# Rotation pipeline: the Vector engine's per-batch copies of the applied product (ps_y to Y) are rescheduled among the closure steps

A Trainium2 kernel in raw Bass, reviewed for correctness before it was run.

## The reference

~~~python
import numpy as np
import jax
import jax.numpy as jnp
def _softmax(x, axis=-1):
    return jax.nn.softmax(x, axis=axis)
def _gelu(x):
    return jax.nn.gelu(x, approximate=True)
def _silu(x):
    return jax.nn.silu(x)
def _sigmoid(x):
    return jax.nn.sigmoid(x)
def _layernorm(x, axis=-1, eps=1e-05):
    m = jnp.mean(x, axis=axis, keepdims=True)
    v = jnp.var(x, axis=axis, keepdims=True)
    return (x - m) / jnp.sqrt(v + eps)
def _scatter_add(tgt, idx, src, axis=0):
    return tgt.at[idx].add(src)
def _segment_sum(src, seg, n):
    return jax.ops.segment_sum(src, seg, n)
kernel_name = 'mk_gnn_resnorm_d4_gnn_r32_4c6b42'
def setup_inputs(seed: int=0):
    np.random.seed(seed)
    _w = jnp.asarray
    def _rec_inputs():
        import jax
        import jax.numpy as jnp
        _gk = jax.random.key(seed)
        x = -0.0006008 + 1.001 * jax.random.normal(jax.random.fold_in(_gk, 1), (3125, 256), jnp.float32)
        src = jax.random.randint(jax.random.fold_in(_gk, 2), (50000,), 0, 3125, jnp.int32)
        dst = jax.random.randint(jax.random.fold_in(_gk, 3), (50000,), 0, 3125, jnp.int32)
        _o = jnp.argsort(dst, stable=True)
        src = src[_o]
        dst = dst[_o]
        edge_type_3 = jax.random.randint(jax.random.fold_in(_gk, 14), (50000,), 0, 3, jnp.int32)
        edge_weight = 0.00540447 + 1.00226 * jax.random.normal(jax.random.fold_in(_gk, 15), (50000,), jnp.float32)
        return (x, src, dst, edge_type_3, edge_weight)
    x, src, dst, edge_type_3, edge_weight = _rec_inputs()
    def _L0_gnn_setup():
        import jax, jax.numpy as jnp
        import numpy as np
        N_NODES = 10000
        N_EDGES = 10000
        D_IN = 256
        D_OUT = 256
        MAX_NORM = 0.95
        def _expmap0(u):
            un = jnp.linalg.norm(u, axis=-1, keepdims=True)
            un_c = jnp.maximum(un, 1e-15)
            return jnp.tanh(un_c) * u / un_c
        key = jax.random.key(seed)
        ks = jax.random.split(key, 7)
        x = jax.random.normal(ks[0], (N_NODES, D_IN), dtype=jnp.float32)
        edge_index = jax.random.randint(ks[1], (2, N_EDGES), 0, N_NODES, dtype=jnp.int64)
        W = jax.random.normal(ks[2], (D_OUT, D_IN), dtype=jnp.float32) * (1.0 / np.sqrt(D_IN))
        b = jax.random.normal(ks[3], (D_OUT,), dtype=jnp.float32) * 0.02
        mag_w = jax.random.normal(ks[4], (1, D_IN), dtype=jnp.float32) * 0.02
        mag_b = jax.random.normal(ks[5], (1,), dtype=jnp.float32) * 0.02
        attn_w = jax.random.normal(ks[6], (1, 2 * D_OUT), dtype=jnp.float32) * (1.0 / np.sqrt(2 * D_OUT))
        return {'x': x, 'edge_index': edge_index, 'W': W, 'b': b, 'mag_w': mag_w, 'mag_b': mag_b, 'attn_w': attn_w}
    _L0_gnn_all = _L0_gnn_setup()
    _L0_gnn_in = {k: v for k, v in _L0_gnn_all.items() if k in ('W', 'b', 'mag_w', 'mag_b', 'attn_w')}
    del _L0_gnn_all
    def _L1_gnn_setup():
        import jax, jax.numpy as jnp
        import numpy as np
        H = 4
        DH = 64
        HID = 256
        EPS = 1e-05
        N_NODES = 625
        N_EDGES = 10000
        N_LAYERS = 3
        def _layer_norm(x, g, b):
            mu = jnp.mean(x, axis=-1, keepdims=True)
            var = jnp.mean((x - mu) ** 2, axis=-1, keepdims=True)
            return (x - mu) * jax.lax.rsqrt(var + EPS) * g + b
        def _message_passing(h, src, tgt, et, Wq, bq, Wk, bk, Wv, bv, Ee, Wo, bo, n_nodes):
            Q = (h @ Wq.T + bq).reshape(-1, H, DH)
            K = (h @ Wk.T + bk).reshape(-1, H, DH)
            V = (h @ Wv.T + bv).reshape(-1, H, DH)
            scores = jnp.einsum('ehd,egd->ehg', Q[src], K[tgt]) / jnp.sqrt(jnp.float32(DH))
            attn = jax.nn.softmax(scores, axis=-1)
            msg = jnp.einsum('ehg,egd->ehd', attn, V[tgt]).reshape(-1, HID)
            msg = msg + Ee[et]
            proj = msg @ Wo.T + bo
            return jax.ops.segment_sum(proj, src, num_segments=n_nodes)
        key = jax.random.key(seed)
        ks = jax.random.split(key, 16)
        def w(k, shape, s=0.05):
            return jax.random.normal(k, shape, jnp.float32) * s
        return {'x': jax.random.normal(ks[0], (N_NODES, HID), jnp.float32), 'edges': jax.random.randint(ks[1], (N_EDGES, 2), 0, N_NODES), 'edge_types': jax.random.randint(ks[2], (N_EDGES,), 0, 3), 'Win': w(ks[3], (HID, HID)), 'b_in': jnp.zeros((HID,), jnp.float32), 'Wq': w(ks[4], (N_LAYERS, HID, HID)), 'bq': jnp.zeros((N_LAYERS, HID), jnp.float32), 'Wk': w(ks[5], (N_LAYERS, HID, HID)), 'bk': jnp.zeros((N_LAYERS, HID), jnp.float32), 'Wv': w(ks[6], (N_LAYERS, HID, HID)), 'bv': jnp.zeros((N_LAYERS, HID), jnp.float32), 'Eemb': w(ks[7], (N_LAYERS, 3, HID)), 'Wo': w(ks[8], (N_LAYERS, HID, HID)), 'bo': jnp.zeros((N_LAYERS, HID), jnp.float32), 'ln_g': jnp.ones((N_LAYERS, HID), jnp.float32), 'ln_b': jnp.zeros((N_LAYERS, HID), jnp.float32), 'W1': w(ks[9], (HID, HID)), 'b1': jnp.zeros((HID,), jnp.float32), 'W2': w(ks[10], (HID, HID)), 'b2': jnp.zeros((HID,), jnp.float32)}
    _L1_gnn_all = _L1_gnn_setup()
    _L1_gnn_in = {k: v for k, v in _L1_gnn_all.items() if k in ('Win', 'b_in', 'Wq', 'bq', 'Wk', 'bk', 'Wv', 'bv', 'Eemb', 'Wo', 'bo', 'ln_g', 'ln_b', 'W1', 'b1', 'W2', 'b2')}
    del _L1_gnn_all
    def _L2_gnn_setup():
        import jax, jax.numpy as jnp
        import numpy as np
        N_NODES = 30000
        N_EDGES = 15000
        IN_DIM = 256
        OUT_DIM = 256
        HEADS = 8
        HEAD_DIM = OUT_DIM // HEADS
        NEG_SLOPE = 0.2
        LN_EPS = 1e-05
        key = jax.random.key(seed)
        ks = jax.random.split(key, 8)
        x = jax.random.normal(ks[0], (N_NODES, IN_DIM), dtype=jnp.float32)
        edge_index = jax.random.randint(ks[1], (2, N_EDGES), 0, N_NODES, dtype=jnp.int64)
        glorot = 1.0 / np.sqrt(IN_DIM)
        W = jax.random.normal(ks[2], (IN_DIM, HEADS * HEAD_DIM), dtype=jnp.float32) * glorot
        att_src = jax.random.normal(ks[3], (HEADS, HEAD_DIM), dtype=jnp.float32) * (1.0 / np.sqrt(HEAD_DIM))
        att_dst = jax.random.normal(ks[4], (HEADS, HEAD_DIM), dtype=jnp.float32) * (1.0 / np.sqrt(HEAD_DIM))
        bias = jnp.zeros((OUT_DIM,), dtype=jnp.float32)
        gamma = jnp.ones((OUT_DIM,), dtype=jnp.float32)
        beta = jnp.zeros((OUT_DIM,), dtype=jnp.float32)
        return {'x': x, 'edge_index': edge_index, 'W': W, 'att_src': att_src, 'att_dst': att_dst, 'bias': bias, 'gamma': gamma, 'beta': beta}
    _L2_gnn_all = _L2_gnn_setup()
    _L2_gnn_in = {k: v for k, v in _L2_gnn_all.items() if k in ('W', 'att_src', 'att_dst', 'bias', 'gamma', 'beta')}
    del _L2_gnn_all
    def _L3_gnn_setup():
        import jax, jax.numpy as jnp
        import numpy as np
        from itertools import combinations
        NDIM = 256
        BATCH = 2048
        def _build_mat(rots, idx_i, idx_j, ndim):
            def step(mat, t):
                i, j, theta = t
                c = jnp.cos(theta)
                s = jnp.sin(theta)
                ri = mat[i]
                rj = mat[j]
                mat = mat.at[i].set(c * ri - s * rj)
                mat = mat.at[j].set(s * ri + c * rj)
                return (mat, None)
            mat0 = jnp.eye(ndim, dtype=rots.dtype)
            mat, _ = jax.lax.scan(step, mat0, (idx_i, idx_j, rots))
            return mat.T
        key = jax.random.key(seed)
        k1, k2 = jax.random.split(key)
        pairs = np.array(list(combinations(range(NDIM), 2)), dtype=np.int32)
        return {'x': jax.random.normal(k1, (BATCH, NDIM), dtype=jnp.float32), 'rots': jax.random.normal(k2, (pairs.shape[0],), dtype=jnp.float32), 'idx_i': jnp.asarray(pairs[:, 0]), 'idx_j': jnp.asarray(pairs[:, 1])}
    _L3_gnn_all = _L3_gnn_setup()
    _L3_gnn_in = {k: v for k, v in _L3_gnn_all.items() if k in ()}
    del _L3_gnn_all
    return {'x': x, 'src': src, 'dst': dst, 'edge_type_3': edge_type_3, 'edge_weight': edge_weight, 'L0_gnn_W': _L0_gnn_in['W'], 'L0_gnn_b': _L0_gnn_in['b'], 'L0_gnn_mag_w': _L0_gnn_in['mag_w'], 'L0_gnn_mag_b': _L0_gnn_in['mag_b'], 'L0_gnn_attn_w': _L0_gnn_in['attn_w'], 'L1_gnn_Win': _L1_gnn_in['Win'], 'L1_gnn_b_in': _L1_gnn_in['b_in'], 'L1_gnn_Wq': _L1_gnn_in['Wq'], 'L1_gnn_bq': _L1_gnn_in['bq'], 'L1_gnn_Wk': _L1_gnn_in['Wk'], 'L1_gnn_bk': _L1_gnn_in['bk'], 'L1_gnn_Wv': _L1_gnn_in['Wv'], 'L1_gnn_bv': _L1_gnn_in['bv'], 'L1_gnn_Eemb': _L1_gnn_in['Eemb'], 'L1_gnn_Wo': _L1_gnn_in['Wo'], 'L1_gnn_bo': _L1_gnn_in['bo'], 'L1_gnn_ln_g': _L1_gnn_in['ln_g'], 'L1_gnn_ln_b': _L1_gnn_in['ln_b'], 'L1_gnn_W1': _L1_gnn_in['W1'], 'L1_gnn_b1': _L1_gnn_in['b1'], 'L1_gnn_W2': _L1_gnn_in['W2'], 'L1_gnn_b2': _L1_gnn_in['b2'], 'L2_gnn_W': _L2_gnn_in['W'], 'L2_gnn_att_src': _L2_gnn_in['att_src'], 'L2_gnn_att_dst': _L2_gnn_in['att_dst'], 'L2_gnn_bias': _L2_gnn_in['bias'], 'L2_gnn_gamma': _L2_gnn_in['gamma'], 'L2_gnn_beta': _L2_gnn_in['beta']}
def reference(x, src, dst, edge_type_3, edge_weight, L0_gnn_W, L0_gnn_b, L0_gnn_mag_w, L0_gnn_mag_b, L0_gnn_attn_w, L1_gnn_Win, L1_gnn_b_in, L1_gnn_Wq, L1_gnn_bq, L1_gnn_Wk, L1_gnn_bk, L1_gnn_Wv, L1_gnn_bv, L1_gnn_Eemb, L1_gnn_Wo, L1_gnn_bo, L1_gnn_ln_g, L1_gnn_ln_b, L1_gnn_W1, L1_gnn_b1, L1_gnn_W2, L1_gnn_b2, L2_gnn_W, L2_gnn_att_src, L2_gnn_att_dst, L2_gnn_bias, L2_gnn_gamma, L2_gnn_beta):
    import jax
    import jax.numpy as jnp
    def _L0_gnn_ref(x, edge_index, W, b, mag_w, mag_b, attn_w):
        import jax, jax.numpy as jnp
        import numpy as np
        N_NODES = 10000
        N_EDGES = 10000
        D_IN = 256
        D_OUT = 256
        MAX_NORM = 0.95
        def _expmap0(u):
            un = jnp.linalg.norm(u, axis=-1, keepdims=True)
            un_c = jnp.maximum(un, 1e-15)
            return jnp.tanh(un_c) * u / un_c
        N = x.shape[0]
        F_out = W.shape[0]
        h_raw = x @ W.T + b
        h_dir = h_raw / jnp.maximum(jnp.linalg.norm(h_raw, axis=-1, keepdims=True), 1e-12)
        h_mag = jax.nn.sigmoid(x @ mag_w.T + mag_b) * 1.5
        h = h_dir * h_mag
        src, tgt = (edge_index[0], edge_index[1])
        h_src = h[src]
        h_tgt = h[tgt]
        a_s, a_t = (attn_w[0, :F_out], attn_w[0, F_out:])
        scores = h_src @ a_s + h_tgt @ a_t
        mx = jnp.maximum(jax.ops.segment_max(scores, tgt, num_segments=N), -1000000000.0)
        ex = jnp.exp(scores - mx[tgt])
        se = jax.ops.segment_sum(ex, tgt, num_segments=N)
        attn_weights = ex / (se[tgt] + 1e-10)
        agg = jax.ops.segment_sum(h_src * attn_weights[:, None], tgt, num_segments=N)
        h_combined = h + agg
        h_poincare = _expmap0(h_combined)
        norms = jnp.linalg.norm(h_poincare, axis=1, keepdims=True)
        return jnp.where(norms > MAX_NORM, h_poincare * (MAX_NORM / (norms + 1e-08)), h_poincare)
    def _L1_gnn_ref(x, edges, edge_types, Win, b_in, Wq, bq, Wk, bk, Wv, bv, Eemb, Wo, bo, ln_g, ln_b, W1, b1, W2, b2):
        import jax, jax.numpy as jnp
        import numpy as np
        H = 4
        DH = 64
        HID = 256
        EPS = 1e-05
        N_NODES = 625
        N_EDGES = 10000
        N_LAYERS = 3
        def _layer_norm(x, g, b):
            mu = jnp.mean(x, axis=-1, keepdims=True)
            var = jnp.mean((x - mu) ** 2, axis=-1, keepdims=True)
            return (x - mu) * jax.lax.rsqrt(var + EPS) * g + b
        def _message_passing(h, src, tgt, et, Wq, bq, Wk, bk, Wv, bv, Ee, Wo, bo, n_nodes):
            Q = (h @ Wq.T + bq).reshape(-1, H, DH)
            K = (h @ Wk.T + bk).reshape(-1, H, DH)
            V = (h @ Wv.T + bv).reshape(-1, H, DH)
            scores = jnp.einsum('ehd,egd->ehg', Q[src], K[tgt]) / jnp.sqrt(jnp.float32(DH))
            attn = jax.nn.softmax(scores, axis=-1)
            msg = jnp.einsum('ehg,egd->ehd', attn, V[tgt]).reshape(-1, HID)
            msg = msg + Ee[et]
            proj = msg @ Wo.T + bo
            return jax.ops.segment_sum(proj, src, num_segments=n_nodes)
        n_nodes = x.shape[0]
        src, tgt = (edges[:, 0], edges[:, 1])
        hidden = x @ Win.T + b_in
        for l in range(N_LAYERS):
            m = _message_passing(hidden, src, tgt, edge_types, Wq[l], bq[l], Wk[l], bk[l], Wv[l], bv[l], Eemb[l], Wo[l], bo[l], n_nodes)
            hidden = jax.nn.relu(_layer_norm(hidden + m, ln_g[l], ln_b[l]))
        adjustment = jax.nn.relu(hidden @ W1.T + b1) @ W2.T + b2
        return x + adjustment
    def _L2_gnn_ref(x, edge_index, W, att_src, att_dst, bias, gamma, beta):
        import jax, jax.numpy as jnp
        import numpy as np
        N_NODES = 30000
        N_EDGES = 15000
        IN_DIM = 256
        OUT_DIM = 256
        HEADS = 8
        HEAD_DIM = OUT_DIM // HEADS
        NEG_SLOPE = 0.2
        LN_EPS = 1e-05
        N = x.shape[0]
        h = (x @ W).reshape(N, HEADS, HEAD_DIM)
        loops = jnp.arange(N, dtype=edge_index.dtype)
        ei = jnp.concatenate([edge_index, jnp.stack([loops, loops])], axis=1)
        src, dst = (ei[0], ei[1])
        a_src = jnp.einsum('nhd,hd->nh', h, att_src)
        a_dst = jnp.einsum('nhd,hd->nh', h, att_dst)
        e = a_src[src] + a_dst[dst]
        e = jnp.where(e > 0, e, NEG_SLOPE * e)
        m = jax.ops.segment_max(e, dst, num_segments=N)
        ex = jnp.exp(e - m[dst])
        denom = jax.ops.segment_sum(ex, dst, num_segments=N)
        alpha = ex / denom[dst]
        out = jax.ops.segment_sum(h[src] * alpha[:, :, None], dst, num_segments=N)
        out = out.reshape(N, OUT_DIM) + bias
        mu = jnp.mean(out, axis=-1, keepdims=True)
        var = jnp.var(out, axis=-1, keepdims=True)
        out = (out - mu) * jax.lax.rsqrt(var + LN_EPS)
        return out * gamma + beta
    def _L3_gnn_ref(x, rots, idx_i, idx_j):
        import jax, jax.numpy as jnp
        import numpy as np
        from itertools import combinations
        NDIM = 256
        BATCH = 2048
        def _build_mat(rots, idx_i, idx_j, ndim):
            def step(mat, t):
                i, j, theta = t
                c = jnp.cos(theta)
                s = jnp.sin(theta)
                ri = mat[i]
                rj = mat[j]
                mat = mat.at[i].set(c * ri - s * rj)
                mat = mat.at[j].set(s * ri + c * rj)
                return (mat, None)
            mat0 = jnp.eye(ndim, dtype=rots.dtype)
            mat, _ = jax.lax.scan(step, mat0, (idx_i, idx_j, rots))
            return mat.T
        m = _build_mat(rots, idx_i, idx_j, x.shape[-1])
        return x @ m
    edge_index = jnp.stack([src, dst])
    edge_index_t = jnp.stack([src, dst], axis=1)
    x = _layernorm(x + _L0_gnn_ref(x, edge_index, L0_gnn_W, L0_gnn_b, L0_gnn_mag_w, L0_gnn_mag_b, L0_gnn_attn_w), axis=-1)
    x = _layernorm(x + _L1_gnn_ref(x, edge_index_t, edge_type_3, L1_gnn_Win, L1_gnn_b_in, L1_gnn_Wq, L1_gnn_bq, L1_gnn_Wk, L1_gnn_bk, L1_gnn_Wv, L1_gnn_bv, L1_gnn_Eemb, L1_gnn_Wo, L1_gnn_bo, L1_gnn_ln_g, L1_gnn_ln_b, L1_gnn_W1, L1_gnn_b1, L1_gnn_W2, L1_gnn_b2), axis=-1)
    x = _layernorm(x + _L2_gnn_ref(x, edge_index, L2_gnn_W, L2_gnn_att_src, L2_gnn_att_dst, L2_gnn_bias, L2_gnn_gamma, L2_gnn_beta), axis=-1)
    x = _layernorm(x + _L3_gnn_ref(x, edge_weight, src, dst), axis=-1)
    return x
_drawn_inputs = setup_inputs
def setup_inputs(seed=0):
    import zlib
    import numpy as np
    out = dict(_drawn_inputs(seed))
    spreads = {'L1_gnn_b_in': (0.0, 0.1),
     'L1_gnn_bq': (0.0, 0.293),
     'L1_gnn_bk': (0.0, 0.347),
     'L1_gnn_bv': (0.0, 0.1),
     'L1_gnn_bo': (0.0, 0.1),
     'L1_gnn_ln_g': (1.0, 0.2),
     'L1_gnn_ln_b': (0.0, 0.1),
     'L1_gnn_b1': (0.0, 0.1),
     'L1_gnn_b2': (0.0, 0.1),
     'L2_gnn_bias': (0.0, 0.1),
     'L2_gnn_gamma': (1.0, 0.2),
     'L2_gnn_beta': (0.0, 0.1)}
    factors = {'L0_gnn_b': 8.0, 'L0_gnn_mag_w': 8.0, 'L0_gnn_attn_w': 57.281}
    for name, (base, spread) in spreads.items():
        noise = np.random.default_rng([zlib.crc32(name.encode()), seed]).standard_normal(out[name].shape)
        drawn = base * np.exp(spread * noise) if base else spread * noise
        out[name] = jnp.asarray(drawn.astype(out[name].dtype))
    for name, factor in factors.items():
        out[name] = (out[name] * factor).astype(out[name].dtype)
    return out
~~~

## The kernel before

This version passed the check below.

Parts that the change does not touch are left out, as marked.

~~~python
from contextlib import ExitStack, contextmanager
import concourse.bass as bass
from concourse import mybir
ALU = mybir.AluOpType
ACT = mybir.ActivationFunctionType
AX = mybir.AxisListType
F32 = mybir.dt.float32
BF16 = mybir.dt.bfloat16
I32 = mybir.dt.int32
P = 128
N, D, E = 3125, 256, 50000
NT = -(-N // P)
NP = NT * P
LASTN = N - (NT - 1) * P
RT = 392
BT = 4
KEYPAD = NP - 1
LO = 64
NBS = 16
SB = NP // NBS
TS = 592
QB = 4
NQ = TS // QB
NBD = 32
DB = NP // NBD
TD = 496
GT = 16
RING, ROWS, LAG = 11, 8, 6
HROW, SPLITS = D + 12, 3
FAR = float(2 ** 100)
BIG = 1e38
HEADS1, DH1, TYPES = 4, 64, 3
HEADS2 = 8
LN_EPS = 1e-5
CS = 64
HS, HL = CS // 2, 5
CB = 4
NCB = RT * P // (CS * CB)
TWO_PI = 6.283185307179586
PI2_A, PI2_B = 6.28125, 0.0019353071795864769
ROUND = 12582912.0
@contextmanager
def phase(nc, tag, names, gathers=()):
    with ExitStack() as ctx:
        sems = {n: ctx.enter_context(nc.semaphore(f"{tag}_{n}")) for n in names.split()}
# ... lines 46 to 203 left out
def sort_tables(nc, K, tag, T, W, rec, oth, kl, trow, pairs, mtab=None, ohtab=None):
    TG, NQ, FULL = -(-T // P), T // QB, T // P
    with ExitStack() as ctx:
        def sb(name, shape, dt=F32):
            return ctx.enter_context(nc.sbuf_tensor(f"{tag}_{name}", shape, dt))
# ... lines 209 to 213 left out
        ps_k = [ctx.enter_context(nc.psum_tensor(f"{tag}_psk{g}", [P, P], F32)) for g in range(TG)]
# ... lines 215 to 288 left out
def type_counts(nc, K, cnttab):
    NH, W3, NB, full = NP // LO, TYPES * LO, RT // BT, [P, RT]
    with ExitStack() as ctx:
        def sb(name, shape, dt=F32):
            return ctx.enter_context(nc.sbuf_tensor(f"tc_{name}", shape, dt))
# ... lines 294 to 297 left out
        ps_h = ctx.enter_context(nc.psum_tensor("tc_psh", [P, 512], F32))
# ... lines 299 to 327 left out
                        pe.wait_ge(s["hot"], i * 4 + par * 2 + 2)
                        for u in range(BT):
                            mm = pe.matmul(ps_h[0:NH, 0:W3], oh_hi[:, par, u, :], oh_lo[:, par, u, :],
                                           start=False, stop=True, skip_group_check=True)
                        mm.then_inc(s["cnt"], 1)
            @block.sync
            def _(sp):
                sp.wait_ge(s["hist"], 1)
                sp.dma_start(cnttab.rearrange("t (h l) -> h t l", l=LO),
                             hist[:, :].rearrange("h (t l) -> h t l", t=TYPES)).then_inc(s["st"], 16)
                sp.wait_ge(s["st"], 16)
def rotation_place(dve, K, B, s):
    rec, none, place, act_f, a, b, c, half_pi, tot, nbi, nbf, placei, batches = (B[n] for n in "rec none place act_f a b c half_pi tot nbi nbf placei batches".split())
    link = linker(dve, s["chain"])
    link(dve.memset(half_pi[:, :], TWO_PI / 4))
    link(dve.memset(none[:, :, 0:2], float(KEYPAD)))
    link(dve.memset(none[:, :, 2:4], 0.0))
    link(dve.tensor_scalar(a[:, :], K["raw_w"][:, :], 1.0 / TWO_PI, ROUND, ALU.mult, ALU.add))
    link(dve.tensor_scalar(a[:, :], a[:, :], ROUND, None, ALU.subtract))
    link(dve.scalar_tensor_tensor(out=b[:, :], in0=a[:, :], scalar=-PI2_A, in1=K["raw_w"][:, :],
                                  op0=ALU.mult, op1=ALU.add))
    link(dve.scalar_tensor_tensor(out=a[:, :], in0=a[:, :], scalar=-PI2_B, in1=b[:, :],
                                  op0=ALU.mult, op1=ALU.add))
    link(dve.tensor_scalar(a[:, :], a[:, :], -TWO_PI / 2, TWO_PI / 2, ALU.max, ALU.min))
    dve.scalar_tensor_tensor(out=c[:, :], in0=a[:, :], scalar=-1.0, in1=a[:, :], op0=ALU.mult,
                             op1=ALU.max).then_inc(s["sin"], 2)
    link(dve.tensor_copy(rec[:, :, 0], K["raw_src"][:, :]))
    link(dve.tensor_copy(rec[:, :, 1], K["raw_dst"][:, :]))
    dve.memset(tot[:, 1:2], 1.0).then_inc(s["pads"], 1)
    dve.wait_ge(s["sins"], 2)
    link(dve.scalar_tensor_tensor(out=rec[:, :, 2], in0=b[:, :], scalar=-2.0, in1=b[:, :],
                                  op0=ALU.mult, op1=ALU.mult))
    link(dve.scalar_tensor_tensor(out=rec[:, :, 3], in0=b[:, :], scalar=2.0, in1=c[:, :],
                                  op0=ALU.mult, op1=ALU.mult))
    link(dve.tensor_tensor(a[:, :], rec[:, :, 0], rec[:, :, 1], ALU.min))
    link(dve.tensor_scalar(act_f[:, :], a[:, :], float(D), None, ALU.is_lt))
    link(dve.memset(b[:, :], 1.0))
    link(dve.tensor_tensor_scan(place[:, :], b[:, :], act_f[:, :], 0.0, ALU.mult, ALU.add))
    dve.tensor_copy(tot[:, 0:1], place[:, RT - 1:RT]).then_inc(s["pads"], 1)
    dve.wait_ge(s["mm"], 1)
    link(dve.tensor_scalar(place[:, :], place[:, :], B["ps_y"][:, 0:1], -1.0 - 2.0 * P * RT, ALU.add, ALU.add))
    link(dve.tensor_tensor(place[:, :], place[:, :], act_f[:, :], ALU.mult))
    link(dve.tensor_scalar(place[:, :], place[:, :], 2.0 * P * RT, None, ALU.add))
    dve.tensor_copy(placei[:, :], place[:, :]).then_inc(s["placed"], 1)
    link(dve.tensor_scalar(nbi[:, 0:1], B["ps_y"][0:1, 1:2], float(2 * CS * CB - 1), None, ALU.add))
    link(dve.tensor_scalar(nbi[:, 1:2], nbi[:, 0:1], (2 * CS * CB).bit_length() - 1, None, ALU.logical_shift_right))
    link(dve.tensor_copy(nbf[:, 0:1], nbi[:, 1:2]))
    link(dve.tensor_scalar(nbf[:, 1:2], nbf[:, 0:1], 1.0, None, ALU.max))
    link(dve.tensor_copy(batches[:, :], nbf[:, 1:2]))
    dve.sem_inc(s["nb"], 1)
def rotation_angles(act, K, B, s):
    a, b, c, half_pi = (B[n] for n in "a b c half_pi".split())
    act.wait_ge(s["sin"], 1)
    act.activation(b[:, :], a[:, :], ACT.Sin, scale=0.5).then_inc(s["sins"], 1)
    act.wait_ge(s["sin"], 2)
    act.activation(c[:, :], c[:, :], ACT.Sin, bias=half_pi[:, 0:1], scale=-0.5).then_inc(s["sins"], 1)
def rotation_count(pe, K, B, s):
    tot, ps_y = (B[n] for n in "tot ps_y".split())
    pe.wait_ge(s["pads"], 2)
    pe.matmul(ps_y[:, 0:1], K["later"][:, :], tot[:, 0:1], start=True, stop=True, skip_group_check=True)
    pe.matmul(ps_y[:, 1:2], K["ones"][:, :], tot[:, 0:1], start=True, stop=True,
              skip_group_check=True).then_inc(s["mm"], 1)
def rotation_blank(sp, K, B, s):
    none, c, steps = (B[n] for n in "none c steps".split())
    sp.wait_ge(s["pads"], 1)
    for half in range(2):
        sp.dma_start(steps[0:P * RT].rearrange("(p h j) c -> p h (j c)", p=P, h=2)[:, half, :],
                     none[:, :, :].rearrange("p j c -> p (j c)")).then_inc(s["padst"], 16)
    sp.dma_start(steps[P * RT:P * RT + CS * CB].rearrange("(p j) c -> p (j c)", p=P),
                 none[:, 0:CS * CB // P, :].rearrange("p j c -> p (j c)")).then_inc(s["padst"], 16)
def rotation_masks(dve, K, B, s):
    ki, kc, kf, kcf, mask, maskT, rc, Y, M = (B[n] for n in "ki kc kf kcf mask maskT rc Y M".split())
    link = linker(dve, s["chain2"])
    dve.wait_ge(s["iota"], 2)
    link(dve.tensor_scalar(kc[:, 1:2], kc[:, 0:1], HS - 1, None, ALU.bitwise_and))
    for v in range(HL):
        link(dve.tensor_scalar(ki[:, 1, :], ki[:, 0, :], HS - 1, v, ALU.bitwise_and, ALU.logical_shift_right))
        link(dve.tensor_copy(kf[:, :], ki[:, 1, :]))
        link(dve.tensor_scalar(kc[:, 2:3], kc[:, 1:2], v, None, ALU.logical_shift_right))
        link(dve.tensor_scalar(kc[:, 3:4], kc[:, 2:3], 1, None, ALU.bitwise_and))
        link(dve.tensor_copy(kcf[:, 0:2], kc[:, 2:4]))
        if v == 0:
            link(dve.tensor_scalar(kcf[:, 2:3], kcf[:, 0:1], -1.0, None, ALU.add))
            link(dve.tensor_scalar(mask[:, :], kf[:, :], kcf[:, 2:3], kcf[:, 1:2], ALU.is_equal, ALU.mult))
        link(dve.tensor_scalar(kcf[:, 2:3], kcf[:, 0:1], 1.0, None, ALU.add))
        link(dve.tensor_scalar(kcf[:, 3:4], kcf[:, 1:2], -1.0, 1.0, ALU.mult, ALU.add))
        link(dve.tensor_scalar(maskT[:, v, :], kf[:, :], kcf[:, 2:3], kcf[:, 3:4], ALU.is_equal, ALU.mult))
    link(dve.tensor_scalar(kc[:, 2:3], kc[:, 0:1], HL, 1, ALU.logical_shift_right, ALU.bitwise_and))
    link(dve.tensor_copy(rc[:, 0:1], kc[:, 2:3]))
    for g in range(2):
        at = slice(g * CS, (g + 1) * CS)
        link(dve.tensor_copy(B["eye"][at, :], K["ident"][at, at]))
    link(dve.memset(B["TF"][:, :, :].rearrange("p c n -> p (c n)"), 0.0))
    link(dve.tensor_scalar(rc[:, 1:2], rc[:, 0:1], 2.0, -1.0, ALU.mult, ALU.add))
    for q in range(2):
        link(dve.tensor_scalar(Y[:, :], K["row"][:, :], float(-q * P), None, ALU.add))
        link(dve.tensor_scalar(M[:, q, :], Y[:, :], K["col"][:, 0:1], None, ALU.is_equal))
    link(dve.memset(B["R"][:, :, :, :].rearrange("p c q n -> p (c q n)"), 0.0))
    link(dve.memset(B["S"][:, 1].rearrange("p c n -> p (c n)"), 0.0))
    dve.sem_inc(s["S"], 1)
    dve.sem_inc(s["init"], 1)
def rotation_vector(dve, K, B, s):
    NCH = 9 + 8 + 2 + 3 + 9
    mask, maskT, rc, rec2, w, own, oth, alpha, beta, la, lb = (B[n] for n in
                                                               "mask maskT rc rec2 w own oth alpha beta la lb".split())
    Am, Bm, Bx, S, T, TF, Y, ps_r, ps_a, ps_w, ps_y, batches = (B[n] for n in
                                                                "Am Bm Bx S T TF Y ps_r ps_a ps_w ps_y batches".split())
    early, late = slice(0, CS), slice(CS, 2 * CS)
    def parameters(link, b, h):
        dve.wait_ge(s["rec"], b * 64 + 64)
        I, J, C1, SN = (rec2[:, :, q] for q in range(4))
        link(dve.tensor_tensor(w[:, 0, :], J, I, ALU.subtract))
        link(dve.scalar_tensor_tensor(out=w[:, 1, :], in0=w[:, 0, :], scalar=rc[:, 0:1], in1=I,
                                      op0=ALU.mult, op1=ALU.add))
        link(dve.scalar_tensor_tensor(out=w[:, 2, :], in0=w[:, 0, :], scalar=rc[:, 0:1], in1=J,
                                      op0=ALU.mult, op1=ALU.subtract))
        link(dve.tensor_scalar(oth[:, :], w[:, 2, :], -1.0, float(D - 1), ALU.mult, ALU.min))
        link(dve.tensor_scalar(own[:, h, :], w[:, 1, :], float(D - 1), None, ALU.min))
        link(dve.tensor_scalar(w[:, 3, :], w[:, 0, :], 0.0, rc[:, 0:1], ALU.not_equal, ALU.max))
        link(dve.scalar_tensor_tensor(out=w[:, 4, :], in0=w[:, 1, :], scalar=float(D), in1=w[:, 3, :],
                                      op0=ALU.is_lt, op1=ALU.mult))
        link(dve.tensor_tensor(alpha[:, :], w[:, 4, :], C1, ALU.mult))
        link(dve.scalar_tensor_tensor(out=beta[:, :], in0=SN, scalar=rc[:, 1:2], in1=w[:, 4, :],
                                      op0=ALU.mult, op1=ALU.mult))
        dve.sem_inc(s["free"], 1)
        dve.sem_inc(s["par"], 1)
    def rights(link, h, cs, last):
        for c in cs:
            link(dve.tensor_scalar(Bm[:, h, c, :], K["row"][:, :], own[:, h, c:c + 1], alpha[:, c:c + 1],
                                   ALU.is_equal, ALU.mult))
            link(dve.tensor_scalar(Bx[:, c, :], K["row"][:, :], oth[:, c:c + 1], beta[:, c:c + 1],
                                   ALU.is_equal, ALU.mult))
        if last:
            link(dve.tensor_tensor(Bm[:, h], Bm[:, h], Bx[:, :, :], ALU.add))
    def lefts(link, h, cs):
        for c in cs:
            link(dve.tensor_scalar(la[:, h, c, :], ps_r[:, c, :], own[:, h, c:c + 1], alpha[:, c:c + 1],
                                   ALU.is_equal, ALU.mult))
            link(dve.tensor_scalar(lb[:, c, :], ps_r[:, c, :], oth[:, c:c + 1], beta[:, c:c + 1],
                                   ALU.is_equal, ALU.mult))
    def joined(link, h):
        link(dve.tensor_tensor(la[:, h], la[:, h], lb[:, :, :], ALU.add))
        dve.sem_inc(s["l"], 1)
        for at in (early, late):
            ins = dve.tensor_tensor(T[at, h, :, 0, :], la[at, h, :, at],
                                    mask[at, :].unsqueeze(1).broadcast_to([CS, CB, CS]), ALU.mult)
        link(ins)
    def turned(link, b, h):
        dve.wait_ge(s["turn"], b + 1)
        link(dve.tensor_tensor(T[:, h, :, 1, :], ps_a[:, :, :],
                               maskT[:, 0, :].unsqueeze(1).broadcast_to([P, CB, CS]), ALU.mult))
        link(dve.tensor_tensor(T[:, h].rearrange("p c k n -> p (c k) n"), T[:, h].rearrange("p c k n -> p (c k) n"),
                               B["eye"][:, :].unsqueeze(1).broadcast_to([P, 2 * CB, CS]), ALU.add))
        for v in range(1, HL):
            ins = dve.tensor_tensor(Am[:, v - 1], ps_a[:, :, :],
                                    maskT[:, v, :].unsqueeze(1).broadcast_to([P, CB, CS]), ALU.mult)
        link(ins)
        dve.sem_inc(s["ti"], 1)
    def added(b, h, v):
        dve.wait_ge(s["w"], b * HL + v)
        dve.tensor_tensor(T[:, h], ps_w[:, :, :, :], T[:, h], ALU.add).then_inc(s["tt"], 1)
    def copied(k, c):
        dve.wait_ge(s["y"], k * CB + c + 1)
        dve.tensor_copy(Y[:, :], ps_y[:, :]).then_inc(s["ys"], 1)
    dve.sem_inc(s["free"], 1)
    n = dve.value_load(batches[0:1, 0:1], min_val=1, max_val=NCB // 2)
    link = linker(dve, s["chain4"])
    parameters(link, 0, 0)
    dve.wait_ge(s["row"], 1)
    lefts(link, 0, range(CB))
    joined(link, 0)
    turned(link, 0, 0)
    rights(link, 0, range(CB), True)
    added(0, 0, 1)
    with dve.Fori(0, n) as i:
        for h in range(2):
            b = i * 2 + h
            g = 1 - h
            link = loop_linker(dve, s["chain3"], b, NCH)
            parameters(link, b + 1, g)
            copied(b, 0)
            dve.tensor_tensor(S[:, h], K["row"][:, :].unsqueeze(1).broadcast_to([P, CB, D]),
                              own[:, h, :].unsqueeze(2).broadcast_to([P, CB, D]), ALU.is_equal).then_inc(s["S"], 1)
            dve.wait_ge(s["tt"], b * 3 + 1)
            added(b, h, 2)
            dve.wait_ge(s["r"], b + 1)
            dve.wait_ge(s["row"], b + 2)
            lefts(link, g, (0, 1))
            copied(b, 1)
            lefts(link, g, (2, 3))
            dve.wait_ge(s["tt"], b * 3 + 2)
            added(b, h, 3)
            joined(link, g)
            copied(b, 2)
            rights(link, g, (0, 1), False)
            dve.wait_ge(s["tt"], b * 3 + 3)
            dve.wait_ge(s["w"], b * HL + 4)
            dve.tensor_tensor(TF[late, :, late], ps_w[late, :, 1, :], T[late, h, :, 1, :], ALU.add).then_inc(s["tl"], 1)
            dve.tensor_tensor(T[early, h, :, 0, :], ps_w[early, :, 0, :], T[early, h, :, 0, :], ALU.add).then_inc(s["te"], 1)
            dve.tensor_tensor(TF[early, :, early], ps_w[early, :, 1, :], T[early, h, :, 1, :], ALU.add).then_inc(s["tz"], 1)
            turned(link, b + 1, g)
            copied(b, 3)
            rights(link, g, (2, 3), False)
            added(b + 1, g, 1)
            rights(link, g, (), True)
    for c in range(CB):
        copied(n * 2, c)
def rotation_tensor(pe, K, B, s):
    own, la, Am, Bm, S, T, TF, X, VX, R, Y = (B[n] for n in "own la Am Bm S T TF X VX R Y".split())
    ps_m, ps_r, ps_a, ps_v, ps_w, ps_R, ps_y, M, batches = (B[n] for n in
                                                            "ps_m ps_r ps_a ps_v ps_w ps_R ps_y M batches".split())
    early, late = slice(0, CS), slice(CS, 2 * CS)
    def rows(b, h):
        pe.wait_ge(s["par"], b + 1)
        for c in range(CB):
            mm = pe.matmul(ps_r[:, c, :], own[:, h, c:c + 1].broadcast_to([P, P]), K["ident"][:, :],
                           start=True, stop=True, skip_group_check=True)
        mm.then_inc(s["row"], 1)
    def turn(b, h):
        pe.wait_ge(s["l"], b + 1)
        pe.sem_inc(s["turns"], 1)
        for c in range(CB):
            for at in (early, late):
                mm = pe.matmul(ps_a[at, c, :], la[at, h, c, at], K["ident"][at, at], start=True, stop=True,
                               skip_group_check=True)
        mm.then_inc(s["turn"], 1)
    def level(h, v):
        pe.sem_inc(s["turns"], 1)
        for c in range(CB):
            for at in (early, late):
                mm = pe.matmul(ps_v[at, c, :], Am[at, v - 1, c, :], T[at, h, c, 0, :], start=True, stop=True,
                               skip_group_check=True)
        mm.then_inc(s["v"], 1)
    def closed(h):
        pe.sem_inc(s["turns"], 1)
        for c in range(CB):
            for at in (early, late):
                pe.matmul(ps_w[at, c, 0, :], T[at, h, c, 1, :], X[at, c, :], start=True, stop=True, skip_group_check=True)
        for c in range(CB):
            for at in (early, late):
                mm = pe.matmul(ps_w[at, c, 1, :], X[at, c, :], T[at, h, c, 1, :], start=True, stop=True,
                               skip_group_check=True)
        mm.then_inc(s["w"], 1)
    def ahead(k, c):
        if c == 0:
            pe.wait_ge(s["rs"], k + 1)
        pe.wait_ge(s["ms"], k * CB + c + 1)
        for q in range(2):
            mm = pe.matmul(ps_y[:, :], R[:, c, q, :], M[:, q, :], start=(q == 0), stop=(q == 1))
        mm.then_inc(s["y"], 1)
    def applied(k, g, c):
        if c == 0:
            pe.wait_ge(s["S"], k + 1)
        pe.wait_ge(s["ys"], k * CB + c + 1)
        for q in range(2):
            mm = pe.matmul(ps_m[:, q, :], S[:, g, c, q * P:(q + 1) * P], Y[:, :], start=False, stop=True,
                           skip_group_check=True)
        mm.then_inc(s["m"], 1)
    pe.wait_ge(s["nb"], 1)
    n = pe.value_load(batches[0:1, 0:1], min_val=1, max_val=NCB // 2)
    pe.wait_ge(s["init"], 1)
    both = M[:, :, :].rearrange("p q n -> p (q n)")
    pe.matmul(ps_m[:, :, :].rearrange("p q n -> p (q n)"), K["ident"][:, :], both, start=True, stop=True,
              skip_group_check=True)
    pe.sem_inc(s["r"], 1)
    rows(0, 0)
    turn(0, 0)
    pe.wait_ge(s["ti"], 1)
    level(0, 1)
    pe.wait_ge(s["vs"], 1)
    closed(0)
    with pe.Fori(0, n) as i:
        for h in range(2):
            b = i * 2 + h
            g = 1 - h
            for v in range(2, HL):
                pe.wait_ge(s["tt"], b * 3 + v - 1)
                level(h, v)
                if v == 2:
                    rows(b + 1, g)
                else:
                    applied(b, g, v - 3)
                pe.wait_ge(s["vs"], b * HL + v)
                closed(h)
                if v == 4:
                    turn(b + 1, g)
                ahead(b, v - 2)
            pe.wait_ge(s["tl"], b + 1)
            pe.sem_inc(s["turns"], 1)
            for c in range(CB):
                mm = pe.matmul(ps_R[0][early, c // 2, c % 2, 0:CS], la[late, h, c, early], TF[late, c, late],
                               start=True, stop=True, skip_group_check=True)
            mm.then_inc(s["v"], 1)
            applied(b, g, CB - 2)
            ahead(b, CB - 1)
            pe.wait_ge(s["ti"], b + 2)
            level(g, 1)
            pe.wait_ge(s["te"], b + 1)
            pe.wait_ge(s["vs"], b * HL + HL)
            pe.sem_inc(s["turns"], 1)
            for c in range(CB):
                mm = pe.matmul(ps_R[1][early, c // 2, c % 2, 0:CS], T[early, h, c, 0, :], VX[early, c, :],
                               start=True, stop=True, skip_group_check=True)
            mm.then_inc(s["w"], 1)
            pe.wait_ge(s["tz"], b + 1)
            pe.wait_ge(s["vs"], b * HL + HL + 1)
            closed(g)
            applied(b, g, CB - 1)
            pe.wait_ge(s["tx"], b + 1)
            for c in range(CB):
                for q in range(2):
                    mm = pe.matmul(ps_R[c // 2][:, c % 2, q, :], Bm[:, h, c, q * P:(q + 1) * P], TF[:, c, :],
                                   start=True, stop=True, skip_group_check=True)
            mm.then_inc(s["r"], 1)
    for c in range(CB):
        ahead(n * 2, c)
        applied(n * 2, 1, c)
def rotation_scalar(act, K, B, s):
    X, VX, TF, R, ps_m, ps_v, ps_R, M, batches = (B[n] for n in "X VX TF R ps_m ps_v ps_R M batches".split())
    early, late = slice(0, CS), slice(CS, 2 * CS)
    def product(b, v):
        act.wait_ge(s["v"], b * HL + v)
        act.activation(X[:, :, :], ps_v[:, :, :], ACT.Copy).then_inc(s["vs"], 1)
    def kept(k, c):
        act.wait_ge(s["m"], k * CB + c + 1)
        act.activation(M[:, :, :], ps_m[:, :, :], ACT.Copy).then_inc(s["ms"], 1)
    act.wait_ge(s["nb"], 1)
    n = act.value_load(batches[0:1, 0:1], min_val=1, max_val=NCB // 2)
    act.sem_inc(s["rs"], 1)
    product(0, 1)
    with act.Fori(0, n) as i:
        for h in range(2):
            b = i * 2 + h
            for v in range(2, HL):
                product(b, v)
                kept(b, v - 2)
            act.wait_ge(s["v"], b * HL + HL)
            act.activation(VX[early, :, :], ps_R[0][early, :, :, 0:CS].rearrange("p a b n -> p (a b) n"),
                           ACT.Copy).then_inc(s["vs"], 1)
            product(b + 1, 1)
            act.wait_ge(s["w"], b * HL + HL)
            act.activation(TF[early, :, late], ps_R[1][early, :, :, 0:CS].rearrange("p a b n -> p (a b) n"),
                           ACT.Copy).then_inc(s["tx"], 1)
            kept(b, CB - 1)
            act.wait_ge(s["r"], b + 2)
            for q in range(2):
                ins = act.activation(R[:, 2 * q:2 * q + 2], ps_R[q][:, :, :, :], ACT.Copy)
            ins.then_inc(s["rs"], 1)
    for c in range(CB):
        kept(n * 2, c)
def rotation_fetch(sp, K, B, s):
    rec2, batches, steps = (B[n] for n in "rec2 batches steps".split())
    def fetch(b):
        sp.wait_ge(s["free"], b + 1)
        for g in range(2):
            for r in range(2):
                at = g * CS + r * HS
                sp.dma_start(rec2[at:at + HS, :, :],
                             steps[bass.ds(b * (CS * CB), CS * CB), :].rearrange("(c g k) f -> g k c f", g=2, k=HS)[g]
                             ).then_inc(s["rec"], 16)
    sp.wait_ge(s["nb"], 1)
    n = sp.value_load(batches[0:1, 0:1], min_val=1, max_val=NCB // 2)
    sp.wait_ge(s["listed"], 1)
    fetch(0)
    with sp.Fori(0, n) as i:
        for h in range(2):
            fetch(i * 2 + h + 1)
def order_and_rotate(nc, K, by_target, by_source, steps, batches, M):
    with ExitStack() as ctx:
        def sb(name, shape, dt=F32):
            return ctx.enter_context(nc.sbuf_tensor(f"or_{name}", shape, dt))
        def pb(name, shape):
            return ctx.enter_context(nc.psum_tensor(f"or_{name}", shape, F32))
        full = [P, RT]
        B = dict(
            rec=sb("rec", [P, RT, 4]), none=sb("none", [P, RT // 2, 4]), place=sb("rplace", full), placei=sb("rplacei", full, I32),
            act_f=sb("act_f", full), a=sb("a", full), b=sb("b", full), c=sb("c", full), half_pi=sb("half_pi", [P, 1]),
            tot=sb("tot", [P, 2]), nbi=sb("nbi", [1, 2], I32), nbf=sb("nbf", [1, 2]), batches=batches, steps=steps, M=M,
            ki=sb("ki", [P, 2, CS], I32), kc=sb("kc", [P, 4], I32), kf=sb("kf", [P, CS]), kcf=sb("kcf", [P, 4]),
            mask=sb("mask", [P, CS]), maskT=sb("maskT", [P, HL, CS]), rc=sb("rc", [P, 2]), rec2=sb("rec2", [P, CB, 4]),
            w=sb("w", [P, 6, CB]), own=sb("own", [P, 2, CB]), oth=sb("oth", [P, CB]), alpha=sb("alpha", [P, CB]),
            beta=sb("beta", [P, CB]), la=sb("la", [P, 2, CB, P]), lb=sb("lb", [P, CB, P]),
            Am=sb("Am", [P, HL - 1, CB, CS]), Bm=sb("Bm", [P, 2, CB, D]), Bx=sb("Bx", [P, CB, D]), S=sb("S", [P, 2, CB, D]),
            T=sb("T", [P, 2, CB, 2, CS]), TF=sb("TF", [P, CB, P]), X=sb("X", [P, CB, CS]), VX=sb("VX", [P, CB, CS]), eye=sb("eye", [P, CS]), R=sb("R", [P, CB, 2, P]), Y=sb("Y", [P, D]),
# ... lines 712 to 717 left out
        for i, given in enumerate((by_target, by_source)):
            W, T = given["W"], given["T"]
            SB, TG = NP // W, -(-T // P)
# ... lines 721 to 776 left out
def segment_sums(nc, tag, K, H, W, htab, adtab, estab, blocks, quads, ohtab, oth, kl, accT, selftab):
    HC = max(1, H // 4)
    H4 = H // HC
    M = H4 * NBD
    S2 = 2 if H > 1 else 1
    C = S2 * H
    ROW0, PAD = 96, 120
    NBT = TD // 4
    NG = TD // GT
    PER = GT // 4
    STEPS = NBT + LAG + 3
    with ExitStack() as ctx:
        def sb(name, shape, dt=F32):
            return ctx.enter_context(nc.sbuf_tensor(f"{tag}_{name}", shape, dt))
        def pb(name, shape):
            return ctx.enter_context(nc.psum_tensor(f"{tag}_{name}", shape, F32))
# ... lines 793 to 803 left out
        with ExitStack() as cp:
            tmp = lambda name, shape, dt=F32: cp.enter_context(nc.sbuf_tensor(f"{tag}_{name}", shape, dt))
# ... lines 806 to 809 left out
            ps_p = [cp.enter_context(nc.psum_tensor(f"{tag}_psp{i}", [P, 512], F32)) for i in range(2 * HC)]
            with phase(nc, tag + "p", "bt load bto adb esb mm cp btx consts") as (block, s):
                NL = 2 if estab is not None else 1
# ... lines 813 to 874 left out
        sm = lambda name, shape, dt=F32: cm.enter_context(nc.sbuf_tensor(f"{tag}_{name}", shape, dt))
        pm = lambda name, shape: cm.enter_context(nc.psum_tensor(f"{tag}_{name}", shape, F32))
# ... lines 877 to 879 left out
        R = sm("R", [P, 2, GT, C], BF16)
# ... lines 881 to 885 left out
        B = sm("B", [P, 2, SPLITS, S2, HC, GT], BF16)
# ... lines 887 to 897 left out
        with ExitStack() as rs:
            rings = [rs.enter_context(nc.semaphore(f"{tag}_ring{r}")) for r in range(RING)]
# ... lines 900 to 1174 left out
        if selftab is not None:
            TQ, NQ4 = 124, TD // 124
            with ExitStack() as cf:
                tf = lambda name, shape, dt=F32: cf.enter_context(nc.sbuf_tensor(f"{tag}_{name}", shape, dt))
# ... lines 1179 to 1183 left out
                ps_f = [cf.enter_context(nc.psum_tensor(f"{tag}_psf{i}", [P, HC, P], F32)) for i in range(4)]
                ps_k = cf.enter_context(nc.psum_tensor(f"{tag}_psk", [P, 512], F32))
# ... lines 1186 to 1236 left out
def sums_to_nodes(nc, tag, K, H, accT, acc, htab, Hd, selftab, selfs):
    with ExitStack() as ctx:
        ps = [ctx.enter_context(nc.psum_tensor(f"{tag}_psb{i}", [P, 512], F32)) for i in range(4)]
# ... lines 1240 to 1262 left out
def project(nc, tag, K, src, w, dst, C=D, bias=None, entry=ACT.Copy):
    with ExitStack() as ctx:
        xT = ctx.enter_context(nc.sbuf_tensor(f"{tag}_xT", [P, 3, 2, P], F32))
        ps_x = [ctx.enter_context(nc.psum_tensor(f"{tag}_psx{i}", [P, 2, P], F32)) for i in range(2)]
        ps_o = [ctx.enter_context(nc.psum_tensor(f"{tag}_pso{i}", [P, 512], F32)) for i in range(4)]
# ... lines 1268 to 1306 left out
def mask_rows(nc, K):
    with ExitStack() as ctx:
        it = ctx.enter_context(nc.sbuf_tensor("mr_i", [P, NBS, NBS], I32))
        n1 = ctx.enter_context(nc.sbuf_tensor("mr_n", [P, NBS, NBS], F32))
        n2 = ctx.enter_context(nc.sbuf_tensor("mr_q", [P, NBS, NBS], F32))
        co = ctx.enter_context(nc.sbuf_tensor("mr_c", [P, 3], F32))
# ... lines 1313 to 1328 left out
def attention_tables(nc, K, l, Hd, io, kvtab, qtab, kv, acc):
    with ExitStack() as ctx:
        def sb(name, shape, dt=F32):
            return ctx.enter_context(nc.sbuf_tensor(f"at_{name}", shape, dt))
        def pb(name, shape):
            return ctx.enter_context(nc.psum_tensor(f"at_{name}", shape, F32))
        G = HEADS1
# ... lines 1336 to 1423 left out
def edge_attention(nc, K, kvtab, qtab, mtab, oth, kl, pairs, kv, acc):
    G, R = HEADS1, 4
    HN = G * NBS
    with ExitStack() as ctx:
        def sb(name, shape, dt=F32):
            return ctx.enter_context(nc.sbuf_tensor(f"ea_{name}", shape, dt))
        def pb(name, shape):
            return ctx.enter_context(nc.psum_tensor(f"ea_{name}", shape, F32))
# ... lines 1432 to 1619 left out
def attention_update(nc, K, l, H, io, acc, cnttab):
    st = K["st"]
    with ExitStack() as ctx:
        def sb(name, shape, dt=F32):
            return ctx.enter_context(nc.sbuf_tensor(f"au_{name}", shape, dt))
        def pb(name, shape):
            return ctx.enter_context(nc.psum_tensor(f"au_{name}", shape, F32))
        G, U = HEADS1, 5
# ... lines 1628 to 1634 left out
        with phase(nc, "au", "load mm ty tys out stat mv eps root rstd z g b relu") as (block, s):
            NL = 10
# ... lines 1637 to 1805 left out
def dense(nc, tag, K, src, w, b, dst, entry=ACT.Copy):
    with nc.sbuf_tensor(f"{tag}_w", [P, 2, D], F32) as ws, nc.sbuf_tensor(f"{tag}_b", [P, D], F32) as bs:
        load(nc, tag + "l", [(ws[:, :, :], w.rearrange("(k p) n -> p k n", p=P)), (bs[:, :], b.partition_broadcast(P))])
        project(nc, tag, K, src, lambda k: ws[:, k, :], lambda t: [dst[:, t, :]], bias=bs, entry=entry)
def type_rows(nc, K):
    with nc.psum_tensor("ps_ty", [P, 512], F32) as ps, phase(nc, "ty", "mm cp") as (block, s):
# ... lines 1812 to 1883 left out
def apply_rotations(nc, K, M, MT, H):
    ps = nc.psum_tensor("ar_ps", [P, 2, D], F32)
# ... lines 1886 to 1898 left out
def program(nc, io, out):
    with ExitStack() as ctx:
        ctx.enter_context(nc.allow_non_contiguous_dma(reason="small tables with a few numbers for each node or edge"))
        def sb(name, shape, dt=F32):
            return ctx.enter_context(nc.sbuf_tensor(name, shape, dt))
        def scratch(name, shape, dt=F32):
            return nc.dram_tensor(name, shape, dt, kind="Internal").ap()
        K = dict(
            marks=[ctx.enter_context(nc.semaphore(f"mark{i}")) for i in range(6)],
            rings=[ctx.enter_context(nc.semaphore(f"ring{i}")) for i in range(4)], mrow=sb("mrow", [P, NBS * NBS], BF16),
            X=sb("X", [P, NT, D]), st=sb("st", [P, 4, NT]),
# ... lines 1910 to 1921 left out
        with ExitStack() as cf:
            local = lambda name, shape, dt=F32: cf.enter_context(nc.sbuf_tensor(name, shape, dt))
# ... lines 1924 to 1926 left out
            with nc.sbuf_tensor("i_row", [P, 2 * P], I32) as K["i_row"]:
# ... lines 1928 to 1942 left out
        with ExitStack() as c0:
            with ExitStack() as cn:
                Hd = cn.enter_context(nc.sbuf_tensor("Hd0", [P, NT, D], F32))
                K["w0"] = cn.enter_context(nc.sbuf_tensor("w0", [P, 2, D + 1], F32))
                K["b0"] = cn.enter_context(nc.sbuf_tensor("b0", [P, D + 1], F32))
                K["att0"] = cn.enter_context(nc.sbuf_tensor("att0", [P, 2, D], F32))
# ... lines 1949 to 1952 left out
                maglog = cn.enter_context(nc.sbuf_tensor("maglog", [P, NT, 1], F32))
                p0 = cn.enter_context(nc.sbuf_tensor("p0", [P, NT, 1], F32))
                p3 = cn.enter_context(nc.sbuf_tensor("p3", [P, NT, SPLITS * HEADS2], BF16))
                q0 = cn.enter_context(nc.sbuf_tensor("q0", [P, NT, 1], F32))
                tmp0 = cn.enter_context(nc.sbuf_tensor("tmp0", [P, NT, D], F32))
# ... lines 1958 to 1960 left out
            accT = c0.enter_context(nc.sbuf_tensor("accT0", [P, 3, DB, NBD], F32))
            segment_sums(nc, "e0", K, 1, HROW, htab, ad0, None, blocks, quads, ohtab, oth_d, kl_d, accT, None)
            acc = c0.enter_context(nc.sbuf_tensor("acc0", [P, NT, D + 1], F32))
            Hd = c0.enter_context(nc.sbuf_tensor("Hd0f", [P, NT, D], F32))
            tmp0 = c0.enter_context(nc.sbuf_tensor("tmp0f", [P, NT, D], F32))
            sums_to_nodes(nc, "e0", K, 1, accT, acc, htab, Hd, None, None)
            layer0_finish(nc, K, Hd[:, :, :], acc, tmp0[:, :, :])
        with ExitStack() as c2:
            part = lambda name, shape: c2.enter_context(nc.sbuf_tensor(name, shape, F32))
            K["bias2"], K["gamma2"], K["beta2"] = (part(n, [P, D]) for n in ("bias2", "gamma2", "beta2"))
            selfs, den = (part(n + "2", [P, NT, HEADS2]) for n in ("selfs", "den"))
            with nc.sbuf_tensor("Hd1", [P, NT, D], F32) as Hd:
                H = Hd[:, :, :]
                kvtab, qtab = scratch("kvtab", (NP, 2 * D)), scratch("qtab", (SB, P, P))
                dense(nc, "win", K, K["X"], io["Win"], io["b_in"], Hd)
                with nc.sbuf_tensor("acc1", [P, HEADS1, SB, NBS], F32) as acc1, \
                        nc.sbuf_tensor("kvring", [P, 4, QB, 2 * D], F32) as kv, nc.Fori(0, 3) as l:
# ... lines 1978 to 1980 left out
                with nc.sbuf_tensor("Qb", [P, NT, D], F32) as Qb:
# ... lines 1982 to 1984 left out
                with ExitStack() as cn:
                    node = lambda t: [Hd[:, t, 0:D]]
                    local = lambda name, shape: cn.enter_context(nc.sbuf_tensor(name, shape, F32))
# ... lines 1988 to 1990 left out
                    as3 = cn.enter_context(nc.sbuf_tensor("as3", [P, NT, SPLITS * HEADS2], BF16))
# ... lines 1992 to 1996 left out
            accT = c2.enter_context(nc.sbuf_tensor("accT2", [P, 3, DB, NBD], F32))
# ... lines 1998 to 2002 left out
        with ExitStack() as c3:
            part = lambda name, shape, dt=F32: c3.enter_context(nc.sbuf_tensor(name, shape, dt))
# ... lines 2005 to 2014 left out
def kernel(**inputs):
# ... lines 2016 to 2032 left out
    for name, a in laid.items():
        a = _np.ascontiguousarray(a)
        arrays[f"in_{name}_dram"] = a
        io[name] = nc.dram_tensor(f"in_{name}_dram", a.shape, _mybir.dt.from_np(a.dtype), kind="ExternalInput").ap()
    out = nc.dram_tensor("out_0_dram", (N, D), F32, kind="ExternalOutput").ap()
# ... lines 2038 to 2041 left out
~~~

## The change

The batch loop overlaps two pieces of work: closing the triangular system of batch b, and applying the previous batch to M through `ahead`, `copied`, `applied` and `kept`. The change moves `copied(b, 0)`, `copied(b, 1)` and `copied(b, 2)` on the Vector engine, each behind the closure step that the Tensor engine needs next, so `added(b, h, 2)`, `added(b, h, 3)` and the TF/T additions no longer queue behind the copy that was moved past them. The arithmetic and the number of increments stay the same; only the Vector program order differs.

~~~diff
--- before.py
+++ after.py
@@ -504,28 +504,28 @@
             b = i * 2 + h
             g = 1 - h
             link = loop_linker(dve, s["chain3"], b, NCH)
             parameters(link, b + 1, g)
-            copied(b, 0)
             dve.tensor_tensor(S[:, h], K["row"][:, :].unsqueeze(1).broadcast_to([P, CB, D]),
                               own[:, h, :].unsqueeze(2).broadcast_to([P, CB, D]), ALU.is_equal).then_inc(s["S"], 1)
             dve.wait_ge(s["tt"], b * 3 + 1)
             added(b, h, 2)
+            copied(b, 0)
             dve.wait_ge(s["r"], b + 1)
             dve.wait_ge(s["row"], b + 2)
             lefts(link, g, (0, 1))
-            copied(b, 1)
             lefts(link, g, (2, 3))
             dve.wait_ge(s["tt"], b * 3 + 2)
             added(b, h, 3)
+            copied(b, 1)
             joined(link, g)
-            copied(b, 2)
             rights(link, g, (0, 1), False)
             dve.wait_ge(s["tt"], b * 3 + 3)
             dve.wait_ge(s["w"], b * HL + 4)
             dve.tensor_tensor(TF[late, :, late], ps_w[late, :, 1, :], T[late, h, :, 1, :], ALU.add).then_inc(s["tl"], 1)
             dve.tensor_tensor(T[early, h, :, 0, :], ps_w[early, :, 0, :], T[early, h, :, 0, :], ALU.add).then_inc(s["te"], 1)
             dve.tensor_tensor(TF[early, :, early], ps_w[early, :, 1, :], T[early, h, :, 1, :], ALU.add).then_inc(s["tz"], 1)
+            copied(b, 2)
             turned(link, b + 1, g)
             copied(b, 3)
             rights(link, g, (2, 3), False)
             added(b + 1, g, 1)
~~~

## The check

The check is the build for the chip, then a run in the instruction-level simulator with its race detector on. The run must end, and the outputs must be finite and agree with the reference within bounds. The ways it can end:

A. it passes
B. a data race: two accesses to the same memory (SBUF, PSUM or DRAM) that nothing orders, a PSUM bank conflict among them
C. a semaphore race: a wait that different increments can meet, or an increment or clear that is not ordered with a wait and can change what the wait sees
D. deadlock or hang: instructions wait on each other for ever, whether the build finds the cycle, the simulator stops, or the run times out
E. NaN or inf turns up in an output or on the way
F. wrong values: finite, but they differ from the reference by more than the check allows
G. a read of memory that was never written or still holds another tile's data, or an access out of bounds
H. the build refuses the kernel: no space, an operand or instruction that the hardware rules do not allow, or a check of the builder such as low-precision accumulation
I. the chip stops the program with an error

## The review, before the run

**Counts.** `copied` does not use `link`, so NCH = 9+8+2+3+9 still matches nine parameter links, eight in `lefts`, two in `joined`, three in `turned` and nine in `rights`. `ys` still rises by four per batch, in the same c order. `S`, `tt`, `l`, `ti`, `tl`, `te` and `tz` keep their totals.

**Deadlock, one trip.**
- `added(b,h,2)` needs w ≥ 5b+2. That `closed(h)` comes before any `applied(b,…)`, so it does not need `ys`.
- `copied(b,0)` needs `ahead(b,0)`, which directly follows that `closed`. At v=3, `applied(b,g,0)` then finds ys ≥ 4b+1.
- `added(b,h,3)` needs the v=3 `closed`, which needs product 3, `kept(b,0)` and `applied(b,g,0)`. All of these are fed by the copy already made.
- `copied(b,1)` precedes `joined`. At v=4, `applied` uses that copy before `turn` waits on `l`.
- `ahead(b,2)` is issued before PE waits on `tl`, so `copied(b,2)` after `tz` can finish. `applied(b,g,2)` follows it.
- `copied(b,3)` needs `kept(b,2)`, which is fed by `applied(b,g,2)`.

There is no cycle. The first `ms` credit is outside the lines shown, but the earlier version needed it equally.

**Y and ps_y.** `copied(b,c)` overwrites Y after y ≥ 4b+c+1, and that increment comes after `applied(b,g,c-1)`. `ahead` rewrites ps_y only after `ms`, which follows `applied`, which waited on `ys`. Safe.

**T, TF, la, Bm.** T additions keep their `tt` and `w` waits. `lefts`, `rights` and the TF writes still come after `dve.wait_ge(s["r"], b + 1)`. After the TF/T additions, ps_w is rewritten only after `tz`. By shape the eight PSUM tensors fit one per bank. Safe.

**S, the least trusted place.** Iteration b writes S[:, h]. Its previous readers are `applied(b-1, g', c)` with g' = 1-(1-h) = h, so the Tensor engine reads the same half for c = 0..3. The last read, c = 3, sits late in PE's iteration b-1:

`closed(g)` / `applied(b, g, CB - 1)` / `pe.wait_ge(s["tx"], b + 1)`

Previously `copied(b, 0)` stood before the S write. Its `dve.wait_ge(s["y"], k * CB + c + 1)` waits for `ahead(b,0)`. That `ahead` waits for `ms` from `kept(b-1,3)`, which waits for `m` from `applied(b-1,h,3)`. This wait was also the write-after-read guard for S.

Now the write follows `parameters` directly. The Vector engine's latest wait on PE is in `added(b,h,1)` at the end of iteration b-1: w ≥ 5b+1. That value comes from `closed(g)`, one step before `applied(b-1,h,3)`. `parameters` waits only on `rec`, a DMA gated by `free`, which the Vector engine itself increments. The chain semaphore is Vector-only. The waits on w ≥ 5b+2, y and r that would cover the read all come after the S write.

With numbers: about 50000·(256/3125)² ≈ 335 active rotations give n = 1, so b = 0 and 1. At b = 0, S[:,0] has no earlier reader. At b = 1 the Vector engine writes S[:,1] having seen w ≥ 6, while `applied(0,1,3)` reads S[:,1,3,:] after the increment to 6. No back edge separates the two, since the h loop is unrolled.

In practice the write probably lands later: one `added`, one large add and nine small operations intervene. Nothing enforces that, and the engines run independently ("Trainium Architecture — The Big Picture" calls unsynchronised access a real hazard). A detector that looks for ordering reports it whatever the values.

The new-data direction is fine: `applied(b+1,…,0)` waits on `S`. Shapes, dtypes, numerics and initialisation are unchanged.

A 8%, B 85%, C 2%, D 2%, E 0.5%, F 1.5%, G 0.5%, H 0.3%, I 0.2%.

Forecast: B

## The result

The version failed with a data race.

~~~text
RaceCondition: Single-core race (core 0)
WRITE(or_S) without proper synchronization with prior op READ(or_S) which is PE instruction #174, but this WRITE is only synchronized with PE instructions through #173.
Prior Instruction I-7820 :  PE Matmult wait:S[or_ys]>=R[PE_tmp_7774] out=[dt.float32@or_psm_set:[[512, 128], [1, 256]]] in=[dt.float32@or_Y_set:[[256, 128], [1, 256]], dt.float32@or_S_set+1792:[[2048, 128], [1, 128]]] start_tensor_calc=False stop_tensor_calc=True tile_size=(128, 128) tile_position=(0, 0) 
Current Instruction I-7230 : DVE TensorTensor out=[dt.float32@or_S_set+1024:[[2048, 128], [1, 1024]]] in=[dt.float32@row_set:[[256, 128], [0, 4], [1, 256]], dt.float32@or_own_set+4:[[8, 128], [1, 4], [0, 256]]] op=AluOpType.is_equal  update:S[or_S]++1
~~~

## The repair

A later version passed the same check. Against the failing version:

~~~diff
--- before.py
+++ after.py
@@ -499,23 +499,23 @@
     turned(link, 0, 0)
     rights(link, 0, range(CB), True)
     added(0, 0, 1)
     with dve.Fori(0, n) as i:
         for h in range(2):
             b = i * 2 + h
             g = 1 - h
             link = loop_linker(dve, s["chain3"], b, NCH)
             parameters(link, b + 1, g)
-            dve.tensor_tensor(S[:, h], K["row"][:, :].unsqueeze(1).broadcast_to([P, CB, D]),
-                              own[:, h, :].unsqueeze(2).broadcast_to([P, CB, D]), ALU.is_equal).then_inc(s["S"], 1)
             dve.wait_ge(s["tt"], b * 3 + 1)
             added(b, h, 2)
             copied(b, 0)
+            dve.tensor_tensor(S[:, h], K["row"][:, :].unsqueeze(1).broadcast_to([P, CB, D]),
+                              own[:, h, :].unsqueeze(2).broadcast_to([P, CB, D]), ALU.is_equal).then_inc(s["S"], 1)
             dve.wait_ge(s["r"], b + 1)
             dve.wait_ge(s["row"], b + 2)
             lefts(link, g, (0, 1))
             lefts(link, g, (2, 3))
             dve.wait_ge(s["tt"], b * 3 + 2)
             added(b, h, 3)
             copied(b, 1)
             joined(link, g)
             rights(link, g, (0, 1), False)
~~~

## Which parts matter

Each of these was run through the same check:

- only the part of the repair at lines 508 to 509 (from `dve.tensor_tensor(S[:, h], K["row"][:, :].unsqueeze(1).broadcast_to([P`) of the failing version: deadlocked ("DeadlockException: Deadlock detected! / simulate(): machine quiescent with 7 timeline(s) still parked — deadlock: /   core 0 I-56046: parked on SemWait { wait: SyncWait { sync_type: semaphore, id: 134, ant_name: Some("or_free"), wait_mode: sem_ge_reg, wait_value: None, wait_reg: Some("SP_tmp_3896") }, receive_overhead_ns: 0 }")
- only the part of the repair at lines 513 to 513 (from `dve.wait_ge(s["r"], b + 1)`) of the failing version: failed with a data race ("RaceCondition: Single-core race (core 0) / WRITE(or_S) without proper synchronization with prior op WRITE(or_S) which is DVE instruction #1399, but this WRITE is only synchronized with DVE instructions through #1398. / Prior Instruction I-7034 : DVE TensorTensor out=[dt.float32@or_S_set:[[2048, 128], [1, 1024]]] in=[dt.float32@row_set:[[256, 128], [0, 4], [1, 256]], dt.float32@or_own_set:[[8, 128], [1, 4], [0, 256]]] op=AluOpType.is_equal  update:S[or_S]++1")

## Why

**The lines.** The change puts `copied(b, 0)` after `added(b, h, 2)`. The write `dve.tensor_tensor(S[:, h], …).then_inc(s["S"], 1)` now directly follows `parameters(link, b + 1, g)`.

**What the tool saw.** The write goes to `or_S_set+1024`. Each half of S holds CB·D = 4·256 = 1024 elements, so this is S[:, 1], written when h = 1. The read is at offset 1792 = 1024 + 3·256, which is S[:, 1, 3, …]. It waits on `or_ys`, so it is the first matmul (q = 0) of `applied(b, g, CB - 1)` in the preceding h = 0 batch, where g = 1.

**The arithmetic.** `w` rises five times per batch: three `closed(h)`, the ps_R[1] group, and `closed(g)`. With one from the prologue, the `closed(g)` of batch b-1 brings `w` to 5b+1.

The line `added(b + 1, g, 1)`, run at the end of batch b-1, waits for exactly that value. It is the Vector engine's last wait on PE before the S write. Apart from the Vector engine's own chain semaphore, `parameters` waits only on `rec`, whose DMA is gated by `free`, and the Vector engine raises `free` itself.

On PE the next matmuls after `closed(g)` are those of `applied(b, g, CB - 1)`. This fits "synchronized with PE instructions through #173" against a read at #174.

**What was lost.** In the passing version `copied(b, 0)` came first and waited for y ≥ 4b+1. PE raises that in `ahead(b,0)`, after the S read in program order. `ahead` also waits on `ms`, which follows `m` from that same `applied`. The copy's wait therefore doubled as the write-after-read guard on S.

**The repair.** It moves the S write below `added(b, h, 2)` and `copied(b, 0)`. Both y ≥ 4b+1 and w ≥ 5b+2 now stand before the write, and both come after the read on PE. This is a cure, because the write really is ordered after the read. The later increment starves nobody. `rotation_masks` gives S its first count, so trip b's increment is first needed by `applied(b+1, …)`.

The new places of `copied(b, 1)` and `copied(b, 2)` stay in the repaired version, so they are not at fault.

**The parts.** Each half of the move alone fails.
- Deleting the early write leaves S at 1, while `applied(1, …, 0)` needs 2. PE should therefore stop there; the message prints only the SP timeline, parked on `or_free`.
- Adding the late write alone leaves the early one in place. The tool then reports a write of S against the early write of S[:, 0], with no ordering between them. The second write is not printed; the inserted one is the natural reading.

**Not settled.** Whether `added(b, h, 2)` alone before the write would suffice was not run; by PE order its wait covers the read. The same gap for S[:, 0] in later trips follows from the printed waits, if the back edge of each engine's own `Fori` orders nothing between engines; no message shows it. The message does not name the loop trip.

## On a chip

The missing order is real, not only a checker's objection: the Vector engine may overwrite S[:, h, 3] before PE has read it, and a chunk of an earlier batch would then be applied with the wrong rows selected. At b = 1 that product is still zero, because `rotation_masks` clears R, so values can suffer from b = 2 on. This rests on the code and on the Trainium skill's "Trainium Architecture — The Big Picture", which says the engines run in parallel and calls unsynchronised access to the same memory a real hazard. How often the write would win is not shown, since several Vector operations and a DMA wait stand before it.

## The review in hindsight

The forecast was right, and the cause was the one the tool reported. The deciding step was to list the S readers by half, find that `applied(b-1,h,3)` comes after `closed(g)` on PE, and compare that with the last value the Vector engine had waited for, "w ≥ 5b+1". The message names that very read and puts the covered point one PE instruction before it.

One flaw is real. The review says "about 50000·(256/3125)² ≈ 335 active rotations give n = 1". The code takes `ALU.min` of the two indices and tests `ALU.is_lt` against D, so a rotation is active when either index is below 256. That gives about 50000·(1 − (2869/3125)²) ≈ 7860 rotations, and (7860 + 511) >> 9 = 16 trips.

The deletion run points the same way. With n = 1 the last fetch needs `free` ≥ 3, which the Vector engine supplies, yet SP was parked on `or_free`.

The slip does not touch the verdict, because b = 1 exists for any n. It did leave out the same hazard on S[:, 0] at later even batches.

## What to carry to other kernels

When a wait is moved on one engine, list every later access it was protecting, not only the instruction it sits beside; here a copy's wait on `y` also guarded a buffer the copy never touches. For each overwrite that no draining barrier or signalled drain orders after its readers, find the last reader on the other engine and check that a semaphore value already waited for is raised by the completion of that reader, or of a later compute instruction on an engine that completes in program order, or by an instruction that follows a wait for one of these. One instruction short is already a race. When an instruction is moved past such a wait, its increment moves too, so check who waits on it: in the runs above, the deletion alone deadlocked and the insertion alone raced.
